# A change to a kernel

A Trainium2 kernel in raw Bass. Each change is traced through the code before it is run; then its result is given, and at the end why.

## The inputs

From the reference program:

~~~python
kernel_name = 'mk_xattn_ffn_d2_seqx_r8_df4a0a'
~~~

The reference program's inputs, by name, type and shape:

~~~text
x: float32 [64, 64, 128]
ctx_768: float32 [64, 64, 96]
mask_BxS_bf1: bool [64, 64]
mask_BxS2_bf1: bool [64, 64]
L0_xattn_Wq: float32 [128, 128]
L0_xattn_Wk: float32 [96, 128]
L0_xattn_Wv: float32 [96, 128]
L0_xattn_W_film_in: float32 [128, 256]
L0_xattn_b_film_in: float32 [256]
L0_xattn_W_film_out: float32 [128, 256]
L0_xattn_b_film_out: float32 [256]
L0_xattn_g_norm_in: float32 [128]
L0_xattn_b_norm_in: float32 [128]
L0_xattn_g_norm_out: float32 [128]
L0_xattn_b_norm_out: float32 [128]
L0_xattn_g_ffn: float32 [128]
L0_xattn_b_ffn: float32 [128]
L0_xattn_W1: float32 [128, 512]
L0_xattn_b1: float32 [512]
L0_xattn_W2: float32 [512, 128]
L0_xattn_b2: float32 [128]
L0_xattn_log_dt: float32 [128]
L0_xattn_A_re: float32 [128, 64]
L0_xattn_A_im: float32 [128, 64]
L0_xattn_C_re: float32 [128, 64]
L0_xattn_C_im: float32 [128, 64]
L0_xattn_D_skip: float32 [128]
L0_xattn_mod_gate: float32 []
L0_ffn_rw1: float32 [128, 512]
L0_ffn_rb1: float32 [512]
L0_ffn_rw2: float32 [512, 8]
L0_ffn_rb2: float32 [8]
L0_ffn_ew1: float32 [8, 128, 512]
L0_ffn_eb1: float32 [8, 512]
L0_ffn_ew2: float32 [8, 512, 128]
L0_ffn_eb2: float32 [8, 128]
L1_xattn_Wq: float32 [128, 128]
L1_xattn_bq: float32 [128]
L1_xattn_Wk: float32 [96, 128]
L1_xattn_bk: float32 [128]
L1_xattn_Wv: float32 [96, 128]
L1_xattn_bv: float32 [128]
L1_xattn_Wo: float32 [128, 128]
L1_xattn_bo: float32 [128]
L1_xattn_scale: float32 [1]
L1_ffn_Wg: float32 [8, 128]
L1_ffn_W1: float32 [8, 256, 128]
L1_ffn_b1: float32 [8, 256]
L1_ffn_A1: float32 [8, 16, 128]
L1_ffn_B1: float32 [8, 256, 16]
L1_ffn_W2: float32 [8, 128, 256]
L1_ffn_b2: float32 [8, 128]
L1_ffn_A2: float32 [8, 16, 256]
L1_ffn_B2: float32 [8, 128, 16]
L1_ffn_W3: float32 [8, 256, 128]
L1_ffn_b3: float32 [8, 256]
L1_ffn_A3: float32 [8, 16, 128]
L1_ffn_B3: float32 [8, 256, 16]
~~~

## The kernel

This version passes the check below. Parts that the changes do not touch are left out, as marked.

~~~python
from contextlib import ExitStack
import numpy as np
import concourse.bass as bass
from concourse import mybir
F32 = mybir.dt.float32
U8 = mybir.dt.uint8
I32 = mybir.dt.int32
U32 = mybir.dt.uint32
F32R = mybir.dt.float32r
ALU = mybir.AluOpType
ACT = mybir.ActivationFunctionType
AX = mybir.AxisListType
P = 128
B, T, D = 64, 64, 128
DC = 96
NT = B * T // P
TB = 4
NBLK = NT // TB
H0, DH0 = 4, 32
H1, DH1 = 16, 8
KTOP = 32
NS = 64
HID = 512
NE = 8
CAP = 512
HE = 256
R = 16
EPS = 1e-5
# ... lines 29 to 34 stand in the diff
                  ("L1_xattn_bv", 1), ("L0_xattn_g_ffn", 1), ("L0_xattn_b_ffn", 1),
                  ("L0_xattn_log_dt", 1), ("L0_xattn_D_skip", 1), ("L0_ffn_eb1", 32),
                  ("L1_ffn_b1", 16), ("L1_ffn_b3", 16)):
    VEC[_name] = (sum(n for _, n in VEC.values()), _n)
NVEC = sum(n for _, n in VEC.values())
class Steps:
    def __init__(self, eng, sem):
        self.eng, self.sem, self.n = eng, sem, 0
    def did(self, ins):
        ins.then_inc(self.sem, 1)
        self.n += 1
    def wait(self):
        self.eng.wait_ge(self.sem, self.n)
    def then(self, ins):
        self.did(ins)
        self.wait()
    def passed(self):
        self.eng.sem_inc(self.sem, 1)
        self.n += 1
        self.wait()
    def clear(self):
        self.wait()
        self.eng.sem_clear(self.sem)
        self.n = 0
class Chip:
    def __init__(self, nc, ctx):
        self.nc, self.ctx = nc, ctx
        self.own, self.before = [], []
    def sb(self, name, shape, dt=F32, ctx=None):
        return (ctx or self.ctx).enter_context(self.nc.sbuf_tensor(name, shape, dt))
    def ps(self, name, shape, ctx, dt=F32):
        return ctx.enter_context(self.nc.psum_tensor(name, shape, dt))
    def sem(self, name):
        self.own.append(self.nc.alloc_semaphore(name=name))
        return self.own[-1]
    def end_phase(self):
        for h in self.own:
            self.nc.sync.sem_clear(h)
        for h in self.before:
            self.nc.release_semaphore(h)
        self.own, self.before = [], self.own
# ... lines 76 to 91 left out
def after(eng, sem, n):
    if not isinstance(n, int) or n > 0:
        eng.wait_ge(sem, n)
def wide(ap, shape):
    return ap.to_broadcast(shape)
# ... lines 97 to 111 left out
def setup(nc, C, A, G):
    with ExitStack() as ctx:
# ... lines 114 to 126 left out
        st = C.sb("st", [P, NT, 6], ctx=ctx)
        tmp = C.sb("tmp", [P, NT], ctx=ctx)
        var = C.sb("var", [P, NT], ctx=ctx)
        var2 = C.sb("var2", [P, NT], ctx=ctx)
        psv = C.ps("psv", [P, 512], ctx)
        pst = C.ps("pst", [P, 512], ctx)
# ... lines 133 to 135 left out
        with nc.Block() as block:
            @block.sync
            def _(sp):
# ... lines 139 to 142 left out
                for name, (at, n) in VEC.items():
                    src = A[name]
                    if len(src.shape) == 1:
                        src = src.rearrange("(c p) -> c p", p=D)
                    else:
                        src = src.rearrange("e (c p) -> (e c) p", p=D)
# ... lines 149 to 198 left out
            def _(pe):
                pe.wait_ge(s["ident"], 1)
                pe.wait_ge(s["vec"], 16 * len(VEC))
                pe.transpose(psv[:, 0:NVEC], vrow[:], G.ident[0:NVEC, 0:NVEC]).then_inc(s["vec_ps"], 1)
                pe.wait_ge(s["tmf"], 1)
                pe.transpose(pst[:, 0:NT], tmf[:], G.ident[0:NT, 0:NT]).then_inc(s["tm_ps"], 1)
# ... lines 205 to 311 left out
def first_attention(nc, C, A, G):
    scale = 1.0 / float(np.sqrt(DH0).astype(np.float32))
    with ExitStack() as ctx:
        def two(name, shape):
            return [C.sb(f"{name}{j}", shape, ctx=ctx) for j in range(2)]
        xs, cs, cb = two("xs", [P, D]), two("cs", [P, DC]), two("cb", [P, DC])
        xf, cf = two("xf", [D, P]), two("cf", [DC, P])
# ... lines 319 to 321 left out
        rs, at, abd = two("rs", [P, 2, H0]), two("at", [P, P]), two("abd", [P, P])
        us, ct, fi = two("us", [DC, P]), two("ct", [D, P]), two("fi", [P, 256])
        xn = C.sb("xn", [P, D], ctx=ctx)
# ... lines 325 to 332 left out
        loaded = [C.sem(f"att0_ctx_loaded{j}") for j in range(2)]
        again = [C.sem(f"att0_ctx_again{j}") for j in range(2)]
        ctx_v = A["ctx_768"].rearrange("b t d -> (b t) d")
        with nc.Block() as block:
# ... lines 337 to 371 left out
                        pool.tensor_copy(xs[g.j][:], G.XT[:, g.t, :]).then_inc(s["xs"], 1)
# ... lines 373 to 381 left out
                        pool.tensor_tensor(G.XM[:, c.t, :], xn[:], fi[c.j][:, D:2 * D], ALU.add).then_inc(s["mod"], 1)
# ... lines 383 to 387 left out
                    pool.tensor_copy(xs[j][:], G.XT[:, j, :]).then_inc(s["xs"], 1)
# ... lines 389 to 475 left out
            def _(dve):
                dve.wait_ge(s["zero"], 6)
                step = Steps(dve, s["dve"])
                def select(x):
# ... lines 480 to 486 left out
                    for r in range(KTOP // 8):
# ... lines 488 to 501 left out
                        src = wk_[j]
# ... lines 503 to 508 left out
                    dve.tensor_scalar(rs[j][:, 1, :], rs[j][:, 1, :], G.tmask[:, bass.ds(t, 1)], None, ALU.mult).then_inc(s["weights"], 1)
                    step.clear()
                sweep(dve, select, 0, 2, NT, NT)
def convolution(nc, C, A, G):
    CH = 16
    NG = D // CH
    with ExitStack() as ctx:
        toe = [C.sb(f"toe{j}", [P, CH, P], ctx=ctx) for j in range(2)]
        psy = [C.ps(f"psy{j}", [P, CH, NT], ctx) for j in range(2)]
# ... lines 518 to 522 left out
        loaded = [C.sem(f"conv_toeplitz_loaded{j}") for j in range(2)]
        with nc.Block() as block:
            @block.sync
            def _(sp):
                sp.wait_ge(s["zero"], 2)
                for g in range(NG):
                    j = g % 2
                    if g >= 2:
                        sp.wait_ge(s["y"], g - 1)
                    for b2 in range(2):
                        src = bass.AP(G.kd.tensor, g * (CH * P) + 1, [[1, T], [P, CH], [1, T]])
                        sp.dma_start(toe[j][T * b2:T * b2 + T, :, T * b2:T * b2 + T], src).then_inc(loaded[j], 16)
            @block.gpsimd
            def _(pool):
                pool.sem_inc(s["y_sum"], 2)
# ... lines 538 to 546 left out
                with pool.Fori(0, NG // 2) as i:
                    for j in range(2):
# ... lines 549 to 551 left out
                        pool.tensor_tensor(yn[j][:], ym[j][:], G.FO[:, :, bass.ds(g * CH + D, CH)], ALU.add).then_inc(s["step"], 1)
                        pool.wait_ge(s["step"], g + 1)
                        pool.tensor_tensor(G.XT[:, :, ch], G.XT[:, :, ch], yn[j][:], ALU.add).then_inc(s["y_sum"], 1)
                pool.wait_ge(s["y_sum"], NG + 2)
            @block.tensor
            def _(pe):
                pe.wait_ge(s["flip"], 3)
                with pe.Fori(0, NBLK // 2) as i:
                    for j in range(2):
                        b = i * 2 + j
                        pe.wait_ge(s["rev_sb"], b + 1)
                        pe.matmul(psr[j][:], flip[:], G.XM[:, bass.ds(b * TB, TB), :], start=True, stop=True).then_inc(s["rev"], 1)
                pe.wait_ge(s["rev_sb"], NBLK + 2)
                with pe.Fori(0, NG // 2) as i:
                    for j in range(2):
                        g = i * 2 + j
                        pe.wait_ge(loaded[j], (i + 1) * 32)
                        pe.wait_ge(s["y_film"], g + 1)
                        for c in range(CH):
                            mm = pe.matmul(psy[j][:, c, :], toe[j][:, c, :], G.XM[:, :, bass.ds(g * CH + c, 1)],
                                           start=True, stop=True)
                        mm.then_inc(s["y"], 1)
            @block.scalar
            def _(act):
                act.sem_inc(s["rev_sb"], 2)
                act.preload_act_table(ACT.Copy)
                with act.Fori(0, NBLK // 2) as i:
                    for j in range(2):
                        b = i * 2 + j
                        act.wait_ge(s["rev"], b + 1)
                        act.activation(G.XM[:, bass.ds(b * TB, TB), :], psr[j][:], ACT.Copy).then_inc(s["rev_sb"], 1)
            @block.vector
            def _(dve):
                dve.sem_inc(s["y_film"], 2)
                with dve.Fori(0, NG // 2) as i:
                    for j in range(2):
                        g = i * 2 + j
                        dve.wait_ge(s["y"], g + 1)
                        dve.wait_ge(s["y_sum"], g + 1)
                        dve.tensor_tensor(ym[j][:], psy[j][:].rearrange("p c b -> p b c"),
                                          G.FO[:, :, bass.ds(g * CH, CH)], ALU.mult).then_inc(s["y_film"], 1)
def normalise_rows(nc, C, G, tag, src, then=None):
    with ExitStack() as ctx:
        st = C.sb(tag + "st", [P, NT, 6], ctx=ctx)
        tmp = C.sb(tag + "tmp", [P, NT], ctx=ctx)
        var = C.sb(tag + "var", [P, NT], ctx=ctx)
        root = C.sb(tag + "root", [P, NT], ctx=ctx)
        s = {n: C.sem(tag + n) for n in ("var", "root", "dve")}
        with nc.Block() as block:
            @block.scalar
            def _(act):
                act.wait_ge(s["var"], 1)
                act.activation(root[:], var[:], ACT.Sqrt).then_inc(s["root"], 1)
            @block.vector
            def _(dve):
                step = Steps(dve, s["dve"])
                step.scratch = G.scratch[:]
                row_statistics(dve, step, src, st)
                mean_and_variance(dve, step, st, G.mean[:], var[:], tmp[:])
                dve.tensor_scalar(var[:], var[:], EPS, None, ALU.add).then_inc(s["var"], 1)
                dve.wait_ge(s["root"], 1)
                step.then(dve.reciprocal(root[:], root[:]))
                newton(dve, step, G.rstd[:], root[:], var[:], tmp[:])
                if then:
                    then(dve, step)
def newton(dve, step, out, r, v, tmp):
    step.then(dve.tensor_tensor(tmp, r, r, ALU.mult))
# ... lines 619 to 741 stand in the diff
                step = Steps(dve, s["dve"])
                with dve.Fori(0, NBLK // 2) as i:
# ... lines 744 to 765 stand in the diff
                with pe.Fori(0, NBLK // 2) as i:
                    for j in range(2):
                        b = i * 2 + j
                        pe.wait_ge(s["xs"], b + 1)
                        pe.wait_ge(s["turned_sb"], b + 1)
                        for k in range(TB):
                            mm = pe.transpose(pst[j][:, k * P:(k + 1) * P], xs[j][:, k, :], G.ident[:])
                        mm.then_inc(s["turned"], 1)
            @block.scalar
            def _(act):
                act.preload_act_table(ACT.Copy)
                act.sem_inc(s["turned_sb"], 2)
                with act.Fori(0, NBLK // 2) as i:
                    for j in range(2):
                        b = i * 2 + j
                        act.wait_ge(s["turned"], b + 3)
                        act.activation(G.XF[:, bass.ds(b * TB * P, TB * P)], pst[j][:], ACT.Copy).then_inc(s["turned_sb"], 1)
def two_largest(dve, step, C, G, lg, w, iota):
    full = [P, NT, NE]
# ... lines 785 to 795 left out
def weigh(dve, step, w):
    step.then(dve.tensor_scalar(w["p"][:, 0, :], w["d"][:], 1.0, None, ALU.add))
    step.then(dve.reciprocal(w["p"][:, 0, :], w["p"][:, 0, :]))
    step.then(dve.tensor_tensor(w["p"][:, 1, :], w["d"][:], w["p"][:, 0, :], ALU.mult))
    full = [P, NT, NE]
    a, b = w["oh"]
    step.then(dve.tensor_tensor(w["e"][:], b[:], wide(w["p"][:, 1, :].unsqueeze(2), full), ALU.mult))
    step.then(dve.tensor_tensor(w["gate"], a[:], wide(w["p"][:, 0, :].unsqueeze(2), full), ALU.mult))
    step.then(dve.tensor_tensor(w["gate"], w["gate"], w["e"][:], ALU.add))
def routing_memory(C, ctx, tag, G):
    w = {"m": C.sb(tag + "m", [P, 2, NT], ctx=ctx), "e": C.sb(tag + "e", [P, NT, NE], ctx=ctx),
         "idx": C.sb(tag + "idx", [P, NT], ctx=ctx), "d": C.sb(tag + "d", [P, NT], ctx=ctx),
# ... lines 808 to 820 stand in the diff
        base = C.sb("rt_base", [P, NE], ctx=ctx)
        spare_i = C.sb("rt_spare_i", [P, 2, NT], dt=I32, ctx=ctx)
# ... lines 823 to 840 stand in the diff
                    sp.dma_start(G.slots_in[k * 8 * P:(k + 1) * 8 * P, :].rearrange("(p r) d -> p (r d)", p=P), z).then_inc(s["cleared"], 16)
                sp.wait_ge(s["cleared"], NE * CAP // P // 8 * 16)
            @block.gpsimd
# ... lines 844 to 897 stand in the diff
                dve.memset(run[0][:, 0, :], 0.0)
                step.then(dve.tensor_copy(run[0][:, 1:NT, :], sel[:, 0:NT - 1, :]))
                src, k = 0, 1
                while k < NT:
                    dve.tensor_copy(run[1 - src][:, 0:k, :], run[src][:, 0:k, :])
                    step.then(dve.tensor_tensor(run[1 - src][:, k:NT, :], run[src][:, k:NT, :], run[src][:, 0:NT - k, :], ALU.add))
                    src, k = 1 - src, 2 * k
                assert src == 1
                dve.sem_inc(s["sel"], 1)
# ... lines 907 to 918 stand in the diff
                    step.then(dve.tensor_tensor(lg[:], oh[:], sel[:], ALU.mult))
                    step.then(dve.tensor_reduce(slot, lg[:], AX.X, ALU.add))
                    step.then(dve.tensor_tensor(lg[:], oh[:], w["e"][:], ALU.mult))
                    step.then(dve.tensor_reduce(keep, lg[:], AX.X, ALU.add))
                    step.did(dve.tensor_tensor(G.prob[:, k, :], w["p"][:, k, :], keep, ALU.mult))
                    step.then(dve.tensor_tensor(slot, slot, keep, ALU.mult))
                    step.did(dve.tensor_copy(G.slot_out[:, k, :], slot))
                    step.then(dve.tensor_tensor(keep, spare[:, k, :], keep, ALU.mult))
                    step.then(dve.tensor_tensor(keep, spare[:, k, :], keep, ALU.subtract))
                    step.then(dve.tensor_tensor(slot, slot, keep, ALU.add))
                    step.then(dve.tensor_copy(G.slot_in[:, k, :], slot))
def add_gated_biases(nc, C, A, G, tag, name, beside=None):
    with ExitStack() as ctx:
# ... lines 932 to 934 left out
        pst = [C.ps(f"{tag}pst{j}", [P, NBLK // 2, P], ctx) for j in range(2)]
        psy = [C.ps(f"{tag}psy{j}", [P, TB, D], ctx) for j in range(6)]
        s = {n: C.sem(tag + n) for n in ("zero", "loaded", "gs", "turned", "turned_sb", "y", "x")}
        with nc.Block() as block:
            @block.gpsimd
            def _(pool):
                pool.memset(gs[:], 0.0).then_inc(s["zero"], 1)
                pool.memset(bd[:], 0.0).then_inc(s["zero"], 1)
                if beside:
                    beside(pool)
            @block.sync
            def _(sp):
                sp.wait_ge(s["zero"], 2)
                for k in range(TB):
                    sp.dma_start(bd[32 * k:32 * k + NE, k, :], A[name]).then_inc(s["loaded"], 16)
            @block.tensor
            def _(pe):
                pe.wait_ge(s["gs"], 1)
                for half in range(2):
                    for k in range(NBLK // 2):
                        b = half * (NBLK // 2) + k
                        mm = pe.transpose(pst[half][:, k, :], gs[:, b, :, :].rearrange("p k e -> p (k e)"), G.ident[:])
                    mm.then_inc(s["turned"], 1)
                pe.wait_ge(s["loaded"], 64)
                for b in range(NBLK):
                    pe.wait_ge(s["turned_sb"], b // (NBLK // 2) + 1)
                    after(pe, s["x"], b - len(psy) + 1)
                    pe.matmul(psy[b % len(psy)][:], gt[:, b, :], bd[:], start=True, stop=True).then_inc(s["y"], 1)
            @block.scalar
            def _(act):
                for half in range(2):
                    act.wait_ge(s["turned"], half + 1)
                    act.activation(gt[:, half * NBLK // 2:(half + 1) * NBLK // 2, :], pst[half][:], ACT.Copy).then_inc(s["turned_sb"], 1)
            @block.vector
            def _(dve):
                dve.wait_ge(s["zero"], 1)
                dve.tensor_copy(gs[:, :, :, 0:NE], G.gate[:].rearrange("p (b k) e -> p b k e", k=TB)).then_inc(s["gs"], 1)
                for b in range(NBLK):
                    dve.wait_ge(s["y"], b + 1)
                    rows = G.X[:, b * TB:(b + 1) * TB, :]
                    dve.tensor_tensor(rows, rows, psy[b % len(psy)][:], ALU.add).then_inc(s["x"], 1)
def send_rows(C, G):
    sent = C.sem("rows_sent")
    def send(pool):
        for t in range(NT):
            for k in range(2):
                pool.indirect_dma_start(G.slots_in, bass.IndirectOffsetOnAxis(ap=G.slot_in[:, k, t:t + 1], axis=0),
                                        G.XT[:, t, :], None).then_inc(sent, 16)
        pool.wait_ge(sent, 2 * NT * 16)
    return send
def first_experts(nc, C, A, G):
    eb1 = VEC["L0_ffn_eb1"][0]
    S = CAP // P
    Q = 4
    with ExitStack() as ctx:
        w1 = [C.sb(f"ew1{j}", [D, HID], ctx=ctx) for j in range(2)]
        w2 = [C.sb(f"ew2{j}", [P, 4, D], ctx=ctx) for j in range(2)]
        xr = [C.sb(f"ex_rows{j}", [P, S, D], ctx=ctx) for j in range(2)]
        xt = [C.sb(f"ex_turned{j}", [D, CAP], ctx=ctx) for j in range(2)]
        hs = [C.sb(f"ex_hs{j}", [P, 4, CAP], ctx=ctx) for j in range(2)]
        ys = [C.sb(f"ex_ys{j}", [P, S, D], ctx=ctx) for j in range(2)]
        gathered = [G.XT[:], G.XF[:].rearrange("p (n d) -> p n d", d=D)]
        psh = [C.ps(f"ex_psh{c}", [P, CAP], ctx) for c in range(4)]
        pst = C.ps("ex_pst", [P, CAP], ctx)
        psy = [C.ps(f"ex_psy{j}", [P, S, D], ctx) for j in range(2)]
        s = {n: C.sem("ex_" + n) for n in ("turned", "turned_sb", "y", "y_sb", "summed")}
        h_ps = [C.sem(f"ex_h_ps{c}") for c in range(4)]
        h_sb = [C.sem(f"ex_h_sb{c}") for c in range(4)]
        loaded = [C.sem(f"ex_weights{j}") for j in range(2)]
        rows = [C.sem(f"ex_rows_loaded{j}") for j in range(2)]
        kept = [C.sem(f"ex_kept{j}") for j in range(2)]
# ... lines 1006 to 1008 left out
        with nc.Block() as block:
# ... lines 1010 to 1025 left out
            def _(pool):
                for j in range(2):
                    pool.wait_ge(kept[j], NE // 2 * 16)
                for t in range(NT):
                    for k in range(2):
                        pool.indirect_dma_start(gathered[k][:, t, :], None, G.slots_out,
                                                bass.IndirectOffsetOnAxis(ap=G.slot_out[:, k, t:t + 1], axis=0)
                                                ).then_inc(fetched[t // (NT // Q)], 16)
            @block.tensor
            def _(pe):
                def turn(e):
                    pe.wait_ge(rows[e % 2], (e // 2 + 1) * 16)
                    after(pe, s["turned_sb"], e)
                    for k in range(S):
                        mm = pe.transpose(pst[:, k * P:(k + 1) * P], xr[e % 2][:, k, :], G.ident[:])
# ... lines 1041 to 1059 left out
            def _(act):
                act.preload_act_table(ACT.Relu)
                for e in range(NE):
                    after(act, s["y"], e - 1)
                    for c in range(4):
                        act.wait_ge(h_ps[c], e + 1)
                        v = eb1 + 4 * e + c
                        act.activation(hs[e % 2][:, c, :], psh[c][:], ACT.Relu, bias=G.vec[:, v:v + 1]).then_inc(h_sb[c], 1)
# ... lines 1068 to 1075 left out
                    dve.tensor_copy(xt[e % 2][:], pst[:]).then_inc(s["turned_sb"], 1)
# ... lines 1077 to 1087 left out
def second_attention(nc, C, A, G):
    bqi, bki, bvi = (VEC["L1_xattn_" + n][0] for n in ("bq", "bk", "bv"))
    HG = 4
    W = 2 * (DH1 + 1)
    with ExitStack() as ctx:
        def two(name, shape):
            return [C.sb(f"a1_{name}{j}", shape, ctx=ctx) for j in range(2)]
# ... lines 1095 to 1104 left out
        rc, oo, of = two("rc", [P, H1]), two("oo", [P, H1, DH1]), two("of", [P, P])
        psx = C.ps("a1_psx", [P, 512], ctx)
        pss = [C.ps(f"a1_pss{h}", [P, 2, 512], ctx) for h in range(2)]
        psp = [C.ps(f"a1_psp{h}", [P, 4, P], ctx) for h in range(2)]
# ... lines 1109 to 1115 left out
            def _(sp):
                for dst, name in ((wq, "Wq"), (wk, "Wk"), (wv, "Wv"), (wo, "Wo")):
                    sp.dma_start(dst[:], A["L1_xattn_" + name]).then_inc(s["weights"], 16)
                sp.dma_start(bo[:], A["L1_xattn_bo"].partition_broadcast(P)).then_inc(s["weights"], 16)
                sp.dma_start(sca[:], A["L1_xattn_scale"].partition_broadcast(P)).then_inc(s["weights"], 16)
# ... lines 1121 to 1287 left out
        lg = C.sb("g1_lg", [P, NT, NE], ctx=ctx)
        w = routing_memory(C, ctx, "g1_", G)
        psw = C.ps("g1_psw", [P, NE], ctx)
        psl = [C.ps(f"g1_psl{j}", [P, TB, NE], ctx) for j in range(2)]
# ... lines 1292 to 1294 left out
            def _(sp):
                sp.dma_start(wg[:], A["L1_ffn_Wg"]).then_inc(s["wg"], 16)
            @block.tensor
            def _(pe):
                pe.sem_inc(s["logits"], 2)
# ... lines 1300 to 1324 left out
                dve.sem_inc(s["logits_sb"], 2)
# ... lines 1326 to 1330 left out
                        dve.tensor_copy(lg[:, bass.ds(b * TB, TB), :], psl[j][:]).then_inc(s["logits_sb"], 1)
# ... lines 1332 to 1336 left out
def second_experts(nc, C, A, G):
    b1i, b3i = VEC["L1_ffn_b1"][0], VEC["L1_ffn_b3"][0]
    NC = HE // P
    with ExitStack() as ctx:
        def two(name, shape, dt=F32):
            return [C.sb(f"e1_{name}{j}", shape, dt, ctx=ctx) for j in range(2)]
# ... lines 1343 to 1350 left out
        w2 = two("w2", [P, NC, D])
# ... lines 1352 to 1356 left out
        psh = [[C.ps(f"e1_ps{m}{c}", [P, TB * P], ctx) for c in range(NC)] for m in (1, 3)]
        psy = [C.ps(f"e1_psy{j}", [P, TB, D], ctx) for j in range(2)]
        s = {n: C.sem("e1_" + n) for n in ("bt", "bt_sb", "w", "w_sb", "w_high", "w_low", "x_high", "x_low", "y", "y_sum")}
        loaded = [C.sem(f"e1_weights{j}") for j in range(2)]
        h_ps = [[C.sem(f"e1_h{m}_ps{c}") for c in range(NC)] for m in (1, 3)]
        silu = [C.sem(f"e1_silu{c}") for c in range(NC)]
        hh_sb = [C.sem(f"e1_hh{c}") for c in range(NC)]
        with nc.Block() as block:
# ... lines 1365 to 1477 left out
            def _(dve):
# ... lines 1479 to 1482 left out
                def take(e, b, n, j):
                    dve.wait_ge(s["y"], n + 1)
                    if e > 0:
                        after(dve, s["y_sum"], n + 1 - NBLK)
                    for k in range(TB):
                        row = G.X[:, bass.ds(b * TB + k, 1), :].rearrange("p a d -> p (a d)")
                        gate = G.gate[:, bass.ds(b * TB + k, 1), e:e + 1].rearrange("p a e -> p (a e)")
                        st = dve.scalar_tensor_tensor(row, psy[j][:, k, :], gate, row, ALU.mult, ALU.add)
                    st.then_inc(s["y_sum"], 1)
                def slot(e, b, n, j):
                    for c in range(NC):
                        k = b3i + NC * e + c
                        dve.wait_ge(h_ps[1][c], n + 1)
# ... lines 1496 to 1503 left out
                for b in range(NBLK):
                    t = slice(b * TB * P, (b + 1) * TB * P)
                    dve.tensor_copy(XH[:, t], G.XF[:, t]).then_inc(s["x_high"], 1)
                experts(dve, slot, fold)
                take(NE - 1, NBLK - 1, NE * NBLK - 1, 1)
def store(nc, C, G):
    done = C.sem("stored")
    ov = G.out.rearrange("(n b) t d -> (b t) n d", b=2)
    with nc.Block() as block:
        @block.sync
        def _(sp):
            for k in range(4):
                sp.dma_start(ov[:, 8 * k:8 * k + 8, :], G.X[:, 8 * k:8 * k + 8, :]).then_inc(done, 16)
            sp.wait_ge(done, 64)
class Globals:
    pass
def program(nc, A, out, last=99):
    with ExitStack() as ctx:
        C, G = Chip(nc, ctx), Globals()
        G.kd = nc.dram_tensor("s4d_kernel", (D, P), F32, kind="Internal").ap()
        G.slots_in = nc.dram_tensor("slots_in", (NE * CAP + 2 * B * T, D), F32, kind="Internal").ap()
        G.slots_out = nc.dram_tensor("slots_out", (NE * CAP, D), F32, kind="Internal").ap()
        G.out = out
        G.X = C.sb("X", [P, NT, D])
        G.XT = C.sb("XT", [P, NT, D])
        G.ctxT = C.sb("ctxT", [DC, B * T])
        G.ident = C.sb("ident", [P, P])
        G.triu = C.sb("triu", [P, P])
        G.ones = C.sb("ones", [P, P])
        G.onesrow = C.sb("onesrow", [1, P])
        G.iota8 = C.sb("iota8", [P, NE])
        G.vec = C.sb("vec", [P, NVEC])
        G.tmask = C.sb("tmask", [P, NT])
        G.mg = C.sb("mg", [P, 1])
        G.dt = C.sb("dt", [P, 1])
        G.mean = C.sb("mean", [P, NT])
        G.rstd = C.sb("rstd", [P, NT])
        G.rstd2 = C.sb("rstd2", [P, NT])
        G.scratch = C.sb("scratch", [P, 8])
        with ExitStack() as early:
# ... lines 1544 to 1553 left out
            setup(nc, C, A, G)
            C.end_phase()
            if last >= 1:
                first_attention(nc, C, A, G)
                C.end_phase()
            if last >= 2:
                convolution(nc, C, A, G)
                C.end_phase()
        with ExitStack() as late:
            G.XF = C.sb("XF", [D, B * T], ctx=late)
            G.gate = C.sb("gate", [P, NT, NE], ctx=late)
            G.slot_in = C.sb("slot_in", [P, 2, NT], dt=U32, ctx=late)
# ... lines 1566 to 1582 stand in the diff
                C.end_phase()
                first_experts(nc, C, A, G)
                C.end_phase()
            if last >= 7:
                normalise_rows(nc, C, G, "ln2_", G.X)
                C.end_phase()
                turn_rows(nc, C, G, "turn2_")
                C.end_phase()
                second_attention(nc, C, A, G)
                C.end_phase()
            if last >= 8:
# ... lines 1594 to 1620 left out
~~~

## The check

Each version is built for the chip and then run in the instruction-level simulator with its race detector on. The run must end, and the outputs must be finite and agree with the reference within bounds. A version can fail by a data race, a semaphore race, a deadlock, NaN or inf, wrong values, a read of memory that it has not written, or a refusal by the build. The simulator fills memory that was never written with NaN and refuses most reads of bytes that still belong to an earlier tile.

## Change 1, to the kernel above

~~~diff
--- before.py
+++ after.py
@@ -29,6 +29,7 @@
 MASKED = -1e30
 TAKEN = -3e38
 TWO_PI = 2.0 * np.pi
+ROOT_SEED = float(0x5F3759DF)
 ROUND = float(1.5 * 2 ** 23)
 VEC = {}
 for _name, _n in (("L0_xattn_b1", 4), ("L0_ffn_rb1", 4), ("L1_xattn_bq", 1), ("L1_xattn_bk", 1),
@@ -619,123 +620,11 @@
     step.then(dve.tensor_tensor(tmp, tmp, v, ALU.mult))
     step.then(dve.tensor_scalar(tmp, tmp, -0.5, 1.5, ALU.mult, ALU.add))
     step.then(dve.tensor_tensor(out, r, tmp, ALU.mult))
-def first_mlp(nc, C, A, G):
-    normalise_rows(nc, C, G, "ln_ffn_", G.XT)
-    C.end_phase()
-    gv, bv = VEC["L0_xattn_g_ffn"][0], VEC["L0_xattn_b_ffn"][0]
-    b1 = VEC["L0_xattn_b1"][0]
-    with ExitStack() as ctx:
-        w1 = C.sb("w1", [D, HID], ctx=ctx)
-        w2 = C.sb("w2", [P, HID // P, D], ctx=ctx)
-        b2 = C.sb("b2", [P, D], ctx=ctx)
-        xs = [C.sb(f"mlp_xs{j}", [P, TB, D], ctx=ctx) for j in range(2)]
-        xf = [C.sb(f"mlp_xf{j}", [D, TB * P], ctx=ctx) for j in range(2)]
-        hs = [C.sb(f"mlp_hs{j}", [P, HID // P, TB * P], ctx=ctx) for j in range(2)]
-        ys = [C.sb(f"mlp_ys{j}", [P, TB, D], ctx=ctx) for j in range(2)]
-        pst = C.ps("mlp_pst", [P, TB * P], ctx)
-        psh = [C.ps(f"mlp_psh{c}", [P, TB * P], ctx) for c in range(4)]
-        psy = [C.ps(f"mlp_psy{j}", [P, TB, D], ctx) for j in range(2)]
-        s = {n: C.sem("mlp_" + n) for n in ("weights", "xs", "turned", "turned_sb", "y", "y_b", "y_sum", "dve")}
-        h_ps = [C.sem(f"mlp_h_ps{c}") for c in range(4)]
-        h_sb = [C.sem(f"mlp_h_sb{c}") for c in range(4)]
-        with nc.Block() as block:
-            @block.sync
-            def _(sp):
-                sp.dma_start(w1[:], A["L0_xattn_W1"]).then_inc(s["weights"], 16)
-                sp.dma_start(w2[:], A["L0_xattn_W2"].rearrange("(c p) d -> p c d", p=P)).then_inc(s["weights"], 16)
-                sp.dma_start(b2[:], A["L0_xattn_b2"].partition_broadcast(P)).then_inc(s["weights"], 16)
-            @block.tensor
-            def _(pe):
-                pe.sem_inc(s["turned"], 2)
-                pe.sem_inc(s["y"], 2)
-                pe.wait_ge(s["weights"], 48)
-                with pe.Fori(0, NBLK // 2) as i:
-                    for j in range(2):
-                        b = i * 2 + j
-                        pe.wait_ge(s["xs"], b + 1)
-                        pe.wait_ge(s["turned_sb"], b + 1)
-                        for k in range(TB):
-                            mm = pe.transpose(pst[:, k * P:(k + 1) * P], xs[j][:, k, :], G.ident[:])
-                        mm.then_inc(s["turned"], 1)
-                        pe.wait_ge(s["turned_sb"], b + 2)
-                        for c in range(4):
-                            pe.wait_ge(h_sb[c], b + 1)
-                            pe.matmul(psh[c][:], w1[:, c * P:(c + 1) * P], xf[j][:], start=True, stop=True).then_inc(h_ps[c], 1)
-                        pe.wait_ge(s["y_b"], b + 1)
-                        for c in range(4):
-                            pe.wait_ge(h_sb[c], b + 2)
-                            for k in range(TB):
-                                mm = pe.matmul(psy[j][:, k, :], hs[j][:, c, k * P:(k + 1) * P], w2[:, c, :],
-                                               start=(c == 0 and k == 0), stop=(c == 3), skip_group_check=True)
-                        mm.then_inc(s["y"], 1)
-            @block.scalar
-            def _(act):
-                act.preload_act_table(ACT.Gelu)
-                act.sem_inc(s["turned_sb"], 1)
-                for c in range(4):
-                    act.sem_inc(h_sb[c], 1)
-                with act.Fori(0, NBLK // 2) as i:
-                    for j in range(2):
-                        b = i * 2 + j
-                        act.wait_ge(s["turned"], b + 3)
-                        act.activation(xf[j][:], pst[:], ACT.Identity, scale=G.vec[:, gv:gv + 1],
-                                       bias=G.vec[:, bv:bv + 1]).then_inc(s["turned_sb"], 1)
-                        act.wait_ge(s["y"], b + 1)
-                        for c in range(4):
-                            act.wait_ge(h_ps[c], b + 1)
-                            act.activation(hs[j][:, c, :], psh[c][:], ACT.Gelu,
-                                           bias=G.vec[:, b1 + c:b1 + c + 1]).then_inc(h_sb[c], 1)
-            @block.vector
-            def _(dve):
-                dve.sem_inc(s["y_b"], 2)
-                step = Steps(dve, s["dve"])
-                def give(b, j):
-                    mean = wide(G.mean[:, bass.ds(b * TB, TB)].unsqueeze(2), [P, TB, D])
-                    rstd = wide(G.rstd[:, bass.ds(b * TB, TB)].unsqueeze(2), [P, TB, D])
-                    step.then(dve.tensor_tensor(xs[j][:], G.XT[:, bass.ds(b * TB, TB), :], mean, ALU.subtract))
-                    dve.tensor_tensor(xs[j][:], xs[j][:], rstd, ALU.mult).then_inc(s["xs"], 1)
-                    step.clear()
-                def take(b, j):
-                    dve.wait_ge(s["y"], b + 3)
-                    dve.tensor_tensor(ys[j][:], psy[j][:], wide(b2[:].unsqueeze(1), [P, TB, D]), ALU.add).then_inc(s["y_b"], 1)
-                    dve.wait_ge(s["y_b"], b + 3)
-                    rows = G.XT[:, bass.ds(b * TB, TB), :]
-                    dve.tensor_tensor(rows, rows, ys[j][:], ALU.add).then_inc(s["y_sum"], 1)
-                dve.wait_ge(s["weights"], 48)
-                give(0, 0)
-                give(1, 1)
-                with dve.Fori(0, NBLK // 2 - 1) as i:
-                    for j in range(2):
-                        take(i * 2 + j, j)
-                        give(i * 2 + 2 + j, j)
-                take(NBLK - 2, 0)
-                take(NBLK - 1, 1)
-                dve.wait_ge(s["y_sum"], NBLK)
-def close_first_attention(nc, C, A, G):
-    with ExitStack() as ctx:
-        g = C.sb("gout", [P, D], ctx=ctx)
-        b = C.sb("bout", [P, D], ctx=ctx)
-        loaded = C.sem("close_loaded")
-        with nc.Block() as block:
-            @block.sync
-            def _(sp):
-                sp.dma_start(g[:], A["L0_xattn_g_norm_out"].partition_broadcast(P)).then_inc(loaded, 16)
-                sp.dma_start(b[:], A["L0_xattn_b_norm_out"].partition_broadcast(P)).then_inc(loaded, 16)
-        def then(dve, step):
-            dve.wait_ge(loaded, 32)
-            full = [P, NT, D]
-            XT = G.XT[:]
-            step.then(dve.tensor_tensor(XT, XT, wide(G.mean[:].unsqueeze(2), full), ALU.subtract))
-            step.then(dve.tensor_tensor(XT, XT, wide(G.rstd[:].unsqueeze(2), full), ALU.mult))
-            step.then(dve.tensor_tensor(XT, XT, wide(g[:].unsqueeze(1), full), ALU.mult))
-            step.then(dve.tensor_tensor(XT, XT, wide(b[:].unsqueeze(1), full), ALU.add))
-            step.then(dve.tensor_tensor(G.X[:], G.X[:], XT, ALU.add))
-        normalise_rows(nc, C, G, "ln_out_", G.XT, then)
-def turn_rows(nc, C, G, tag, keep=False):
+def turn_rows(nc, C, G, tag):
     with ExitStack() as ctx:
         xs = [C.sb(f"{tag}xs{j}", [P, TB, D], ctx=ctx) for j in range(2)]
         pst = [C.ps(f"{tag}pst{j}", [P, TB * P], ctx) for j in range(2)]
-        s = {n: C.sem(tag + n) for n in ("xs", "kept", "turned", "turned_sb", "dve")}
+        s = {n: C.sem(tag + n) for n in ("xs", "turned", "turned_sb", "dve")}
         with nc.Block() as block:
             @block.vector
             def _(dve):
@@ -744,22 +633,11 @@
                     for j in range(2):
                         b = i * 2 + j
                         dve.wait_ge(s["turned"], b + 1)
-                        if keep:
-                            dve.wait_ge(s["kept"], b + 1)
                         mean = wide(G.mean[:, bass.ds(b * TB, TB)].unsqueeze(2), [P, TB, D])
                         rstd = wide(G.rstd[:, bass.ds(b * TB, TB)].unsqueeze(2), [P, TB, D])
                         step.then(dve.tensor_tensor(xs[j][:], G.X[:, bass.ds(b * TB, TB), :], mean, ALU.subtract))
                         dve.tensor_tensor(xs[j][:], xs[j][:], rstd, ALU.mult).then_inc(s["xs"], 1)
                         step.clear()
-            if keep:
-                @block.gpsimd
-                def _(pool):
-                    pool.sem_inc(s["kept"], 2)
-                    with pool.Fori(0, NBLK // 2) as i:
-                        for j in range(2):
-                            b = i * 2 + j
-                            pool.wait_ge(s["xs"], b + 1)
-                            pool.tensor_copy(G.XT[:, bass.ds(b * TB, TB), :], xs[j][:]).then_inc(s["kept"], 1)
             @block.tensor
             def _(pe):
                 pe.sem_inc(s["turned"], 2)
@@ -808,13 +686,44 @@
          "oh": [C.sb(tag + f"oh{k}", [P, NT, NE], ctx=ctx) for k in range(2)],
          "p": C.sb(tag + "p", [P, 2, NT], ctx=ctx), "gate": G.gate[:]}
     return w
-def first_router(nc, C, A, G):
-    rb1 = VEC["L0_ffn_rb1"][0]
+def block_statistics(dve, step, src, w):
+    for k in range(TB):
+        step.did(dve.bn_stats(w["st"][:, k, :], src[:, k, :]))
+    step.wait()
+    for k in range(TB):
+        m = dve.bn_aggr(w["mv"][:, k, :], w["st"][:, k, :])
+    return m
+def inverse_root(pool, step, w, done):
+    v, r, a = w["v"][:], w["rstd"][:], w["a"][:]
+    step.then(pool.tensor_scalar(v, w["mv"][:, :, 1], EPS, None, ALU.add))
+    step.then(pool.tensor_scalar(r.bitcast(I32), v.bitcast(I32), -0.5, ROOT_SEED, ALU.mult, ALU.add))
+    for k in range(3):
+        step.then(pool.tensor_tensor(a, r, r, ALU.mult))
+        step.then(pool.tensor_tensor(a, a, v, ALU.mult))
+        step.then(pool.tensor_scalar(a, a, -0.5, 1.5, ALU.mult, ALU.add))
+        m = pool.tensor_tensor(r, r, a, ALU.mult)
+        if k < 2:
+            step.then(m)
+    m.then_inc(done, 1)
+def normalise_block(dve, out, src, w):
+    for k in range(TB):
+        m = dve.tensor_scalar(out[:, k, :], src[:, k, :], w["mv"][:, k, 0:1], w["rstd"][:, k:k + 1], ALU.subtract, ALU.mult)
+    return m
+def first_mlp_and_router(nc, C, A, G):
+    gv, bv = VEC["L0_xattn_g_ffn"][0], VEC["L0_xattn_b_ffn"][0]
+    b1, rb1 = VEC["L0_xattn_b1"][0], VEC["L0_ffn_rb1"][0]
+    NH = HID // P
     with ExitStack() as ctx:
-        w1 = C.sb("rw1", [D, HID], ctx=ctx)
-        w2 = C.sb("rw2", [P, 4, NE], ctx=ctx)
-        b2 = C.sb("rb2", [P, NE], ctx=ctx)
-        hs = [C.sb(f"rt_hs{j}", [P, 4, TB * P], ctx=ctx) for j in range(2)]
+        def two(name, shape):
+            return [C.sb(f"{name}{j}", shape, ctx=ctx) for j in range(2)]
+        w1, rw1 = C.sb("w1", [D, HID], ctx=ctx), C.sb("rw1", [D, HID], ctx=ctx)
+        w2, rw2 = C.sb("w2", [P, NH, D], ctx=ctx), C.sb("rw2", [P, NH, NE], ctx=ctx)
+        b2, gout, bout, rb2 = (C.sb(n, [P, k], ctx=ctx) for n, k in (("b2", D), ("gout", D), ("bout", D), ("rb2", NE)))
+        xs, xf, xf1 = two("mlp_xs", [P, TB, D]), two("mlp_xf", [D, TB * P]), two("rt_xf", [D, TB * P])
+        hs, rs = two("mlp_hs", [P, NH, TB * P]), two("rt_rs", [P, NH, TB * P])
+        nb = C.sb("mlp_nb", [P, TB, D], ctx=ctx)
+        st = [{n: C.sb(f"mlp_ln{q}_{n}", sh, ctx=ctx) for n, sh in (("st", [P, TB, 6]), ("mv", [P, TB, 2]), ("v", [P, TB]),
+               ("a", [P, TB]), ("rstd", [P, TB]))} for q in range(3)]
         lg = C.sb("rt_lg", [P, NT, NE], ctx=ctx)
         sel = C.sb("rt_sel", [P, NT, NE], ctx=ctx)
         run = [C.sb(f"rt_run{k}", [P, NT, NE], ctx=ctx) for k in range(2)]
@@ -823,18 +732,27 @@
         spare = C.sb("rt_spare", [P, 2, NT], ctx=ctx)
         zeros = C.sb("rt_zeros", [P, 4, 2 * D], ctx=ctx)
         w = routing_memory(C, ctx, "rt_", G)
-        psh = [C.ps(f"rt_psh{c}", [P, TB * P], ctx) for c in range(4)]
-        psl = [C.ps(f"rt_psl{j}", [P, TB, NE], ctx) for j in range(2)]
-        psp = C.ps("rt_psp", [P, NT, NE], ctx)
-        s = {n: C.sem("rt_" + n) for n in ("weights", "logits", "logits_sb", "d", "exp", "sel", "pos", "dve", "spare", "zeros", "cleared")}
-        h_ps = [C.sem(f"rt_h_ps{c}") for c in range(4)]
-        h_sb = [C.sem(f"rt_h_sb{c}") for c in range(4)]
+        pst = C.ps("mlp_pst", [P, TB * P], ctx)
+        psh = [C.ps(f"mlp_psh{c}", [P, TB * P], ctx) for c in range(NH)]
+        psy = [C.ps(f"mlp_psy{j}", [P, TB, D], ctx) for j in range(2)]
+        psl = C.ps("rt_psl", [P, 2, NT, NE], ctx)
+        s = {n: C.sem("mlp_" + n) for n in (
+            "weights", "xs", "turned", "xf", "y", "y_taken", "biased", "xn", "turned1", "xf1", "logits",
+            "d", "exp", "sel", "pos", "dve", "pool", "spare", "zeros", "cleared")}
+        var, root = ([C.sem(f"mlp_{n}{q}") for q in range(3)] for n in ("var", "root"))
+        h_ps, h_sb, r_ps, r_sb = ([C.sem(f"mlp_{n}{c}") for c in range(NH)] for n in ("h_ps", "h_sb", "r_ps", "r_sb"))
+        def blk(t):
+            return 0 <= t < NBLK
         with nc.Block() as block:
             @block.sync
             def _(sp):
-                sp.dma_start(w1[:], A["L0_ffn_rw1"]).then_inc(s["weights"], 16)
-                sp.dma_start(w2[:], A["L0_ffn_rw2"].rearrange("(c p) e -> p c e", p=P)).then_inc(s["weights"], 16)
-                sp.dma_start(b2[:], A["L0_ffn_rb2"].partition_broadcast(P)).then_inc(s["weights"], 16)
+                for dst, src in ((w1[:], A["L0_xattn_W1"]), (w2[:], A["L0_xattn_W2"].rearrange("(c p) d -> p c d", p=P)),
+                                 (b2[:], A["L0_xattn_b2"].partition_broadcast(P)),
+                                 (gout[:], A["L0_xattn_g_norm_out"].partition_broadcast(P)),
+                                 (bout[:], A["L0_xattn_b_norm_out"].partition_broadcast(P)),
+                                 (rw1[:], A["L0_ffn_rw1"]), (rw2[:], A["L0_ffn_rw2"].rearrange("(c p) e -> p c e", p=P)),
+                                 (rb2[:], A["L0_ffn_rb2"].partition_broadcast(P))):
+                    sp.dma_start(dst, src).then_inc(s["weights"], 16)
                 sp.wait_ge(s["zeros"], 1)
                 z = zeros[:].rearrange("p a d -> p (a d)")
                 for k in range(NE * CAP // P // 8):
@@ -844,54 +762,124 @@
             def _(pool):
                 pool.memset(zeros[:], 0.0).then_inc(s["zeros"], 1)
                 pool.iota(spare_i[:], pattern=[[P * NT, 2], [P, NT]], base=NE * CAP, channel_multiplier=1).then_inc(s["spare"], 1)
+                pool.wait_ge(s["weights"], 8 * 16)
+                step = Steps(pool, s["pool"])
+                for t in range(-2, NBLK + 1):
+                    for q, b in ((0, t + 2), (1, t - 1), (2, t - 1)):
+                        if blk(b):
+                            pool.wait_ge(var[q], b + 1)
+                            inverse_root(pool, step, st[q], root[q])
+                    if blk(t + 2):
+                        rows = slice((t + 2) * TB, (t + 3) * TB)
+                        pool.wait_ge(s["xs"], t + 3)
+                        pool.tensor_tensor(G.XT[:, rows, :], G.XT[:, rows, :], wide(b2[:].unsqueeze(1), [P, TB, D]), ALU.add)
+                        pool.tensor_tensor(G.X[:, rows, :], G.X[:, rows, :], wide(bout[:].unsqueeze(1), [P, TB, D]), ALU.add).then_inc(s["biased"], 1)
             @block.tensor
             def _(pe):
-                pe.sem_inc(s["logits"], 2)
-                pe.wait_ge(s["weights"], 48)
-                with pe.Fori(0, NBLK // 2) as i:
-                    for j in range(2):
-                        b = i * 2 + j
-                        for c in range(4):
-                            pe.wait_ge(h_sb[c], b + 1)
-                            pe.matmul(psh[c][:], w1[:, c * P:(c + 1) * P], G.XF[:, bass.ds(b * TB * P, TB * P)],
-                                      start=True, stop=True).then_inc(h_ps[c], 1)
-                        pe.wait_ge(s["logits_sb"], b + 1)
-                        for c in range(4):
-                            pe.wait_ge(h_sb[c], b + 2)
+                pe.wait_ge(s["weights"], 8 * 16)
+                for t in range(-1, NBLK + 3):
+                    if blk(t + 1):
+                        j = (t + 1) % 2
+                        pe.wait_ge(s["xs"], t + 2)
+                        after(pe, s["xf"], t + 1)
+                        after(pe, s["xf1"], t - 2)
+                        for k in range(TB):
+                            mm = pe.transpose(pst[:, k * P:(k + 1) * P], xs[j][:, k, :], G.ident[:])
+                        mm.then_inc(s["turned"], 1)
+                    if blk(t):
+                        pe.wait_ge(s["xf"], t + 1)
+                        for c in range(NH):
+                            after(pe, r_sb[c], t - 2)
+                            pe.matmul(psh[c][:], w1[:, c * P:(c + 1) * P], xf[t % 2][:], start=True, stop=True).then_inc(h_ps[c], 1)
+                    if blk(t - 3):
+                        b = t - 3
+                        for c in range(NH):
+                            pe.wait_ge(r_sb[c], b + 1)
                             for k in range(TB):
-                                mm = pe.matmul(psl[j][:, k, :], hs[j][:, c, k * P:(k + 1) * P], w2[:, c, :],
-                                               start=(c == 0 and k == 0), stop=(c == 3), skip_group_check=True)
+                                mm = pe.matmul(psl[:, 0, b * TB + k, :], rs[b % 2][:, c, k * P:(k + 1) * P], rw2[:, c, :],
+                                               start=(c == 0 and k == 0), stop=(c == NH - 1), skip_group_check=True)
                         mm.then_inc(s["logits"], 1)
+                    if blk(t - 2):
+                        b = t - 2
+                        pe.wait_ge(s["xn"], b + 1)
+                        after(pe, s["xf"], min(t + 2, NBLK))
+                        for k in range(TB):
+                            mm = pe.transpose(pst[:, k * P:(k + 1) * P], G.XT[:, b * TB + k, :], G.ident[:])
+                        mm.then_inc(s["turned1"], 1)
+                    if blk(t):
+                        after(pe, s["y_taken"], t - 1)
+                        for c in range(NH):
+                            pe.wait_ge(h_sb[c], t + 1)
+                            for k in range(TB):
+                                mm = pe.matmul(psy[t % 2][:, k, :], hs[t % 2][:, c, k * P:(k + 1) * P], w2[:, c, :],
+                                               start=(c == 0 and k == 0), stop=(c == NH - 1), skip_group_check=True)
+                        mm.then_inc(s["y"], 1)
+                    if blk(t - 2):
+                        b = t - 2
+                        pe.wait_ge(s["xf1"], b + 1)
+                        for c in range(NH):
+                            after(pe, h_sb[c], min(t + 1, NBLK))
+                            pe.matmul(psh[c][:], rw1[:, c * P:(c + 1) * P], xf1[b % 2][:], start=True, stop=True).then_inc(r_ps[c], 1)
                 pe.wait_ge(s["sel"], 1)
-                pe.matmul(psp[:], G.triu[:], sel[:], start=True, stop=False)
-                pe.matmul(psp[:], G.ones[:], run[1][:], start=False, stop=True).then_inc(s["pos"], 1)
+                pe.matmul(psl[:, 1, :, :], G.triu[:], sel[:], start=True, stop=False)
+                pe.matmul(psl[:, 1, :, :], G.ones[:], run[1][:], start=False, stop=True).then_inc(s["pos"], 1)
             @block.scalar
             def _(act):
-                act.preload_act_table(ACT.Exp)
-                for c in range(4):
-                    act.sem_inc(h_sb[c], 1)
-                with act.Fori(0, NBLK // 2) as i:
-                    for j in range(2):
-                        b = i * 2 + j
-                        act.wait_ge(s["logits"], b + 1)
-                        for c in range(4):
-                            act.wait_ge(h_ps[c], b + 1)
-                            act.activation(hs[j][:, c, :], psh[c][:], ACT.Relu,
-                                           bias=G.vec[:, rb1 + c:rb1 + c + 1]).then_inc(h_sb[c], 1)
+                act.preload_act_table(ACT.Gelu)
+                for t in range(-1, NBLK + 2):
+                    if blk(t + 1):
+                        act.wait_ge(s["turned"], t + 2)
+                        act.activation(xf[(t + 1) % 2][:], pst[:], ACT.Identity, scale=G.vec[:, gv:gv + 1],
+                                       bias=G.vec[:, bv:bv + 1]).then_inc(s["xf"], 1)
+                    if blk(t):
+                        for c in range(NH):
+                            act.wait_ge(h_ps[c], t + 1)
+                            act.activation(hs[t % 2][:, c, :], psh[c][:], ACT.Gelu, bias=G.vec[:, b1 + c:b1 + c + 1]).then_inc(h_sb[c], 1)
+                    if blk(t - 2):
+                        b = t - 2
+                        act.wait_ge(s["turned1"], b + 1)
+                        act.activation(xf1[b % 2][:], pst[:], ACT.Identity).then_inc(s["xf1"], 1)
+                        for c in range(NH):
+                            act.wait_ge(r_ps[c], b + 1)
+                            act.activation(rs[b % 2][:, c, :], psh[c][:], ACT.Relu, bias=G.vec[:, rb1 + c:rb1 + c + 1]).then_inc(r_sb[c], 1)
                 act.wait_ge(s["d"], 1)
                 act.activation(w["d"][:], w["d"][:], ACT.Exp).then_inc(s["exp"], 1)
             @block.vector
             def _(dve):
-                dve.sem_inc(s["logits_sb"], 2)
                 step = Steps(dve, s["dve"])
-                dve.wait_ge(s["weights"], 48)
-                with dve.Fori(0, NBLK // 2) as i:
-                    for j in range(2):
-                        b = i * 2 + j
-                        dve.wait_ge(s["logits"], b + 3)
-                        dve.tensor_tensor(lg[:, bass.ds(b * TB, TB), :], psl[j][:], wide(b2[:].unsqueeze(1), [P, TB, NE]),
-                                          ALU.add).then_inc(s["logits_sb"], 1)
-                dve.wait_ge(s["logits_sb"], NBLK + 2)
+                dve.wait_ge(s["weights"], 8 * 16)
+                for t in range(-2, NBLK + 2):
+                    close, last = t - 1, t - 2
+                    if blk(last):
+                        x, xt = (m[:, last * TB:(last + 1) * TB, :] for m in (G.X, G.XT))
+                        dve.wait_ge(root[2], last + 1)
+                        normalise_block(dve, xt, x, st[2]).then_inc(s["xn"], 1)
+                    if blk(t + 2):
+                        b = t + 2
+                        x = G.XT[:, b * TB:(b + 1) * TB, :]
+                        after(dve, s["xs"], b)
+                        block_statistics(dve, step, x, st[0]).then_inc(var[0], 1)
+                    if blk(close):
+                        xt = G.XT[:, close * TB:(close + 1) * TB, :]
+                        dve.wait_ge(s["y"], close + 1)
+                        dve.wait_ge(s["biased"], close + 1)
+                        dve.tensor_tensor(xt, xt, psy[close % 2][:], ALU.add).then_inc(s["y_taken"], 1)
+                        dve.wait_ge(s["y_taken"], close + 1)
+                        block_statistics(dve, step, xt, st[1]).then_inc(var[1], 1)
+                    if blk(t + 2):
+                        dve.wait_ge(root[0], b + 1)
+                        after(dve, s["turned"], b - 1)
+                        normalise_block(dve, xs[b % 2], x, st[0]).then_inc(s["xs"], 1)
+                    if blk(close):
+                        x = G.X[:, close * TB:(close + 1) * TB, :]
+                        dve.wait_ge(root[1], close + 1)
+                        step.then(normalise_block(dve, nb, xt, st[1]))
+                        step.then(dve.tensor_tensor(nb[:], nb[:], wide(gout[:].unsqueeze(1), [P, TB, D]), ALU.mult))
+                        step.then(dve.tensor_tensor(x, x, nb[:], ALU.add))
+                        after(dve, s["xn"], close)
+                        block_statistics(dve, step, x, st[2]).then_inc(var[2], 1)
+                dve.wait_ge(s["logits"], NBLK)
+                step.then(dve.tensor_tensor(lg[:], psl[:, 0, :, :], wide(rb2[:].unsqueeze(1), [P, NT, NE]), ALU.add))
                 two_largest(dve, step, C, G, lg[:], w, G.iota8)
                 dve.sem_inc(s["d"], 1)
                 step.then(dve.tensor_tensor(sel[:], w["oh"][0][:], w["oh"][1][:], ALU.add))
@@ -907,12 +895,12 @@
                 dve.wait_ge(s["exp"], 1)
                 weigh(dve, step, w)
                 dve.wait_ge(s["pos"], 1)
-                step.then(dve.tensor_scalar(w["e"][:], psp[:], float(CAP), None, ALU.is_lt))
+                step.then(dve.tensor_scalar(w["e"][:], psl[:, 1, :, :], float(CAP), None, ALU.is_lt))
                 step.then(dve.tensor_tensor(G.gate[:], G.gate[:], w["e"][:], ALU.mult))
                 dve.wait_ge(s["spare"], 1)
                 step.did(dve.tensor_copy(spare[:], spare_i[:]))
                 step.then(dve.tensor_scalar(base[:], G.iota8[:], float(CAP), float(NE * CAP), ALU.mult, ALU.add))
-                step.then(dve.tensor_tensor(sel[:], psp[:], wide(base[:].unsqueeze(1), [P, NT, NE]), ALU.add))
+                step.then(dve.tensor_tensor(sel[:], psl[:, 1, :, :], wide(base[:].unsqueeze(1), [P, NT, NE]), ALU.add))
                 slot, keep = w["m"][:, 0, :], w["m"][:, 1, :]
                 for k in range(2):
                     oh = w["oh"][k]
@@ -1566,17 +1554,7 @@
             G.slot_out = C.sb("slot_out", [P, 2, NT], dt=U32, ctx=late)
             G.prob = C.sb("prob", [P, 2, NT], ctx=late)
             if last >= 3:
-                first_mlp(nc, C, A, G)
-                C.end_phase()
-            if last >= 4:
-                close_first_attention(nc, C, A, G)
-                C.end_phase()
-                normalise_rows(nc, C, G, "ln1_", G.X)
-                C.end_phase()
-                turn_rows(nc, C, G, "turn1_", keep=True)
-                C.end_phase()
-            if last >= 5:
-                first_router(nc, C, A, G)
+                first_mlp_and_router(nc, C, A, G)
                 C.end_phase()
             if last >= 6:
                 add_gated_biases(nc, C, A, G, "gb0_", "L0_ffn_eb2", send_rows(C, G))
~~~

### Trace

1. Hunks in order.
- `ROOT_SEED` is added.
- `first_mlp`, `close_first_attention` and the `keep` path of `turn_rows` (with semaphore `kept`) go.
- Helpers `block_statistics`, `inverse_root`, `normalise_block` come.
- `first_mlp_and_router` gets three sets `st[q]`, buffers `xs/xf/xf1/hs/rs/nb`, PSUM `pst`, `psh` x4, `psy` x2, `psl`, and 42 semaphores.
- All five engine programs are unrolled over `t`; `psp` becomes `psl[:, 1]`.
- `program` calls one phase instead of five.

2. Space. `psl` is 2·32·8·4 = 2048 bytes, one bank; 1+4+2+1 = 8 banks, exactly PSUM. In SBUF the new phase adds about 40 KiB over the old router (second hidden buffer, xs/xf/xf1, weights). The visible long-lived tiles are near 70 KiB and the phase near 70 KiB, far below the limit.

3. Is `inverse_root` legal and accurate? GpSimd touches only SBUF: `mv`, `v`, `a`, `rstd`. The integer view is multiplied by -0.5 and 0x5F3759DF added. For v near 1, bits 1.065e9 give about 1.065e9, inside int32. The Trainium skill states that the ordinary GpSimd elementwise path computes in fp32, so rounding costs around a hundred ulps of seed, and three Newton steps from a 3.4 % seed reach fp32 accuracy. Each dependent step is waited on through `step.then`; the last fires `done`.

4. Set `st[0]`. DVE at t writes stats of b=t+2 after `after(dve, s["xs"], b)`, so the previous normalise has finished reading `mv` and `rstd`. `var[0]` releases Pool, `root[0]` releases the normalise. Pool's next `rstd` write needs the next `var[0]`, which lies behind that xs wait. For `st[1]`, `step.then(normalise_block(dve, nb, xt, st[1]))` finishes before the next stats. For `st[2]`, `after(dve, s["xn"], close)` needs blocks 0..close-1 normalised. All three sets are ordered.

5. Python names in the vector loop. The second `if blk(t + 2)` uses `x`, last set to the XT block b; the intervening close branch sets only `xt`. The nb step then uses `xt` of close, and `x` is reset to G.X. The names agree.

6. XT and X. Pool adds `b2` to XT after `xs` reaches t+3, that is after block t+2 was read. The X add follows and carries `biased`; each core finishes its share of one instruction before the next and both cover the same partitions, so `biased` stands for both. DVE waits `biased` ≥ close+1 before XT += psy and later X += nb. `xn` overwrites XT with normalised X after `root[2]`; the earlier read of that XT was waited on. PE's transpose waits `xn` ≥ b+1. The arithmetic equals the old: MLP residual plus b2, LN, gain, X + bout + term, LN into XT.

7. First trips for deadlock. t=-2: var0=1, root0=1, xs=1. PE t=-1 turns block 0, ACT gives xf=1. PE t=0: xs≥2, xf≥1, turned=2, h matmuls, then h_sb≥1; ACT t=0 makes xf=2, then Gelu; y=1. DVE t=1: var0=4, y≥1, biased≥1, y_taken=1, var1=1, root0≥4, turned≥2, xs=4, root1≥1, var2=1. Pool t=1 serves q0, q1, q2 in that order, matching. DVE t=2 top: root2≥1, xn=1. PE t=2: xs≥4, xn≥1, xf≥4 (ACT t=2 consumes turned=4), y=3, xf1≥1, h_sb≥3. No cycle.

8. Middle trip t=4. PE needs xs≥6 (DVE t=3), xf≥5, xf1≥2; r_sb≥2; logits b=1 with r_sb≥2; xn≥3 (DVE t=4 top, after Pool t=3); xf≥6 from ACT t=4; y_taken≥3 (DVE t=3). DVE t=4 needs y≥4, made by PE t=3, and turned≥5, made there too. Every need points backwards.

9. Tail. PE t=7: no block 8; `after(pe, s["xf"], min(9,8))` is 8. t=8: b=6, h_sb≥8. t=9: b=7, xn≥8 from DVE t=9. t=10: logits b=7, r_sb≥8. ACT ends at t=9 with b=7, Pool at t=8, DVE at t=9. Totals reach 8.

10. `pst` reuse. Block t+1 waits xf≥t+1 and xf1≥t-2; the last router transpose was block t-3, and t-2 covers it. The router transpose waits xf≥t+2, the read just started. At t=7..9, with no block transpose, the preceding `pe.wait_ge(s["xf1"], b + 1)` of the former trip covers it. ACT and PE never share the bank.

11. `psh` reuse. First-layer matmuls at t wait r_sb≥t-2, the Relu of router block t-3; for t<3 the Gelu of t-1 was awaited through h_sb before y. Router matmuls wait h_sb≥t+1; at t=8 and 9 the preceding user is Relu of b-1, awaited by the logits group with r_sb≥b. `psy` waits y_taken≥t-1, the read of block t-2.

12. The old ACT wait on `y` before writing `hs` is gone. Is `hs[t%2]` still free? Its readers are the y matmuls of t-2. ACT waits h_ps≥t+1, from a matmul issued after them, and the Trainium skill states that matmuls start and complete in program order. The same argument serves `rs` (logits b-2 at PE trip b+1, before r_ps of b at b+2), `xf` and `xf1`. `xs` has its own wait turned≥b-1.

13. Shared bank `psl`. Each block's `start` clears bits over the bank, not data, and earlier logits groups are finished, so their values stay. DVE reads only after logits≥8. The position matmul waits `sel`, set after DVE finished with logits; its `start` clears, then the second adds on the same columns. DVE then waits `pos`. No two engines meet in the bank.

14. Removed outputs. XF is no longer written here; `first_experts` uses it as a gather destination and `turn_rows` "turn2_" rewrites it before attention. G.mean and G.rstd are rewritten by "ln2_". XT holds the normalised rows for `send_rows`. Exp after a Gelu preload depends on a table load inserted before the activation; Relu and Identity are fillers in every set.

15. Weighing: no fault was found. The riskiest access is ACT's `hs` write without the old `y` wait, closed by `act.wait_ge(h_ps[c], t + 1)` and in-order matmul completion. What remains is the bitcast `tensor_scalar` on GpSimd, whose treatment in the builder is not printed. A pass is expected.

Verdict before the run: it passes the check (chance of passing: 83 in 100).

### Result

The version passed the check.

## Why change 1 passed

A near version was refused by the build:

~~~text
AssertionError: tensor_scalar on nc.gpsimd: op0=add and op1=pow must each be one of bypass, add, subtract, mult, max, min, is_equal, is_gt, is_ge, is_le, is_lt, the Pool engine's TENSOR_SCALAR op set (neuron-cc: NCC_IXCG966 "Instruction engine check failed (Pool)"; a bit-vector op pair is a Vector-engine-only form there, NCC_IBIR766). not_equal and the bit-vector ops run on nc.vector.tensor_scalar; divide, pow, mod and abs_max on neither engine's tensor_scalar
  line 1546, in program: first_mlp_and_router(nc, C, A, G)
  line 758, in first_mlp_and_router: @block.gpsimd
  line 768, in _: inverse_root(pool, st[q], n, s["var"], s["root"])
[cut]
~~~

From that version to this one (the hunks that bear on the fault; 5 others are left out):

~~~diff
--- before.py
+++ after.py
@@ -30,4 +30,5 @@
 TAKEN = -3e38
 TWO_PI = 2.0 * np.pi
+ROOT_SEED = float(0x5F3759DF)
 ROUND = float(1.5 * 2 ** 23)
 VEC = {}
@@ -692,16 +693,17 @@
     for k in range(TB):
         m = dve.bn_aggr(w["mv"][:, k, :], w["st"][:, k, :])
-        if k < TB - 1:
-            step.did(m)
-    var.did(m)
-    var.wait()
-    step.did(dve.tensor_scalar(w["v"][:], w["mv"][:, :, 1], EPS, None, ALU.add))
-    dve.wait_ge(root, var.n)
-    step.then(dve.tensor_tensor(w["a"][:], w["r"][:], w["r"][:], ALU.mult))
-    step.then(dve.scalar_tensor_tensor(w["a"][:], w["a"][:], -0.5, w["v"][:], ALU.mult, ALU.mult))
-    step.then(dve.scalar_tensor_tensor(w["rstd"][:], w["a"][:], 1.5, w["r"][:], ALU.add, ALU.mult))
-def inverse_root(pool, w, n, var, root):
-    pool.wait_ge(var, n)
-    pool.tensor_scalar(w["r"][:], w["mv"][:, :, 1], EPS, -0.5, ALU.add, ALU.pow).then_inc(root, 1)
+    return m
+def inverse_root(pool, step, w, done):
+    v, r, a = w["v"][:], w["rstd"][:], w["a"][:]
+    step.then(pool.tensor_scalar(v, w["mv"][:, :, 1], EPS, None, ALU.add))
+    step.then(pool.tensor_scalar(r.bitcast(I32), v.bitcast(I32), -0.5, ROOT_SEED, ALU.mult, ALU.add))
+    for k in range(3):
+        step.then(pool.tensor_tensor(a, r, r, ALU.mult))
+        step.then(pool.tensor_tensor(a, a, v, ALU.mult))
+        step.then(pool.tensor_scalar(a, a, -0.5, 1.5, ALU.mult, ALU.add))
+        m = pool.tensor_tensor(r, r, a, ALU.mult)
+        if k < 2:
+            step.then(m)
+    m.then_inc(done, 1)
 def normalise_block(dve, out, src, w):
     for k in range(TB):
@@ -761,10 +764,10 @@
                 pool.iota(spare_i[:], pattern=[[P * NT, 2], [P, NT]], base=NE * CAP, channel_multiplier=1).then_inc(s["spare"], 1)
                 pool.wait_ge(s["weights"], 8 * 16)
-                n = 0
+                step = Steps(pool, s["pool"])
                 for t in range(-2, NBLK + 1):
-                    for q, there in ((0, blk(t + 2)), (1, blk(t - 1)), (2, blk(t - 1))):
-                        if there:
-                            n += 1
-                            inverse_root(pool, st[q], n, s["var"], s["root"])
+                    for q, b in ((0, t + 2), (1, t - 1), (2, t - 1)):
+                        if blk(b):
+                            pool.wait_ge(var[q], b + 1)
+                            inverse_root(pool, step, st[q], root[q])
                     if blk(t + 2):
                         rows = slice((t + 2) * TB, (t + 3) * TB)
~~~

The version holds most narrowly in `inverse_root`, which runs on GpSimd. The near version formed the inverse root in one instruction, `pool.tensor_scalar(w["r"][:], w["mv"][:, :, 1], EPS, -0.5, ALU.add, ALU.pow)`. The build refused it: op0=add and op1=pow must each be in the Pool engine's TENSOR_SCALAR op set, and pow is not. The rule comes from the message, which cites neuron-cc's NCC_IXCG966 and adds that pow is on neither engine's `tensor_scalar`. No skill page lists that set.

This version keeps the work on Pool but uses only listed ops there: `ALU.add` for EPS, then `ALU.mult, ALU.add` for the seed with `ROOT_SEED`, then `mult` and `add` in the three refinement rounds. The Trainium skill states that ordinary GpSimd elementwise work computes in fp32. For an input of 1.0 the seed bits come, before fp32 rounding, to 1065353216 × -0.5 + 1597463007 = 1064786399, which fits int32, and three rounds remove the rounding and the seed error. `step.then` orders each dependent Pool instruction, and the last fires `done`, which is `root[q]`.

The refusal came at build, so the near version's ordering of engines was not run.

The trace in hindsight. The forecast was right. One sentence of step 1 is false: four engine programs are unrolled over `t`, not five, since the sync program only issues its DMAs and loops over `k`; nothing later rests on it. Step 3 decided most, since it followed the seed's bits, the fp32 rounding and the three rounds; its legality check covered memory only, though, and never compared the ops with what Pool accepts, which is where the near version broke. Steps 4 and 7 to 13 hold, and the numbers recount correctly: 42 semaphores in step 1, 8 PSUM banks in step 2, `y_taken` at 3 and `turned` at 5 in the middle trip of step 8. The pass settles the doubt left in step 15, the `bitcast` form of `tensor_scalar` on GpSimd, for the build and the simulator; a chip was not run. Step 14 leans partly on left-out lines about who later reads `G.mean`, `G.rstd` and XF.

To carry over. When arithmetic moves to GpSimd's `tensor_scalar`, check both ops of each instruction against that engine's allowed set, as well as operand memory and the accuracy of any substitute formula.
